# A change to a kernel

A Trainium2 kernel in raw Bass. Each change is traced through the code before it is run; then its result is given, and at the end why.

## The inputs

From the reference program:

~~~python
kernel_name = 'mk_conv_preact_d2_conv_nchw512_9b6a3e'
_drawn_inputs = setup_inputs
def setup_inputs(seed: int = 0):
    np.random.seed(seed)
    _w = jnp.asarray
    def _rec_inputs():
        import jax
        import jax.numpy as jnp
        _gk = jax.random.key(seed)
        x = -0.000125 + 0.9999 * jax.random.normal(jax.random.fold_in(_gk, 1), (16, 512, 64, 64), jnp.float32)
        return x
    x = _rec_inputs()
    def _L0_conv_setup():
        import jax, jax.numpy as jnp
        import numpy as np
        THRESHOLD = 0.625
        key = jax.random.key(seed)
        k1, k2 = jax.random.split(key)
        x = jax.random.normal(k1, (16, 512, 64, 64), dtype=jnp.float32)
        negative_dict = 0.02 * jax.random.truncated_normal(k2, -2.0, 2.0, (512, 512), dtype=jnp.float32)
        return {'x': x, 'negative_dict': negative_dict}
    _L0_conv_all = _L0_conv_setup()
    _L0_conv_in = {k: v for k, v in _L0_conv_all.items() if k in ('negative_dict', )}
    del _L0_conv_all
    def _L1_conv_setup():
        import jax, jax.numpy as jnp
        import numpy as np
        from jax import lax
        B, C, H, W = (32, 512, 56, 56)
        CO = 512
        EPS = 1e-05
        def binarize(x):
            xc = jnp.clip(x, -1.0, 1.0)
            return xc + lax.stop_gradient(jnp.sign(x) - xc)
        def batchnorm(y, g, b, m, v):
            inv = g * lax.rsqrt(v + EPS)
            return y * inv[None, :, None, None] + (b - m * inv)[None, :, None, None]
        key = jax.random.key(seed)
        ks = jax.random.split(key, 11)
        return {'x': jax.random.normal(ks[0], (B, C, H, W), dtype=jnp.float32), 'w_dw': jax.random.normal(ks[1], (C, 1, 3, 3), dtype=jnp.float32), 'w_pw': jax.random.normal(ks[2], (CO, C, 1, 1), dtype=jnp.float32), 'g1': jax.random.uniform(ks[3], (C,), dtype=jnp.float32), 'b1': jax.random.normal(ks[4], (C,), dtype=jnp.float32), 'm1': jax.random.normal(ks[5], (C,), dtype=jnp.float32), 'v1': jax.random.uniform(ks[6], (C,), dtype=jnp.float32), 'g2': jax.random.uniform(ks[7], (CO,), dtype=jnp.float32), 'b2': jax.random.normal(ks[8], (CO,), dtype=jnp.float32), 'm2': jax.random.normal(ks[9], (CO,), dtype=jnp.float32), 'v2': jax.random.uniform(ks[10], (CO,), dtype=jnp.float32)}
    _L1_conv_all = _L1_conv_setup()
    _L1_conv_in = {k: v for k, v in _L1_conv_all.items() if k in ('w_dw', 'w_pw', 'g1', 'b1', 'm1', 'v1', 'g2', 'b2', 'm2', 'v2', )}
    del _L1_conv_all
    return {
        "x": x,
        "L0_conv_negative_dict": _L0_conv_in["negative_dict"],
        "L1_conv_w_dw": _L1_conv_in["w_dw"],
        "L1_conv_w_pw": _L1_conv_in["w_pw"],
        "L1_conv_g1": _L1_conv_in["g1"],
        "L1_conv_b1": _L1_conv_in["b1"],
        "L1_conv_m1": _L1_conv_in["m1"],
        "L1_conv_v1": _L1_conv_in["v1"],
        "L1_conv_g2": _L1_conv_in["g2"],
        "L1_conv_b2": _L1_conv_in["b2"],
        "L1_conv_m2": _L1_conv_in["m2"],
        "L1_conv_v2": _L1_conv_in["v2"],
    }
def setup_inputs(seed=0):
    import zlib
    import numpy as np
    out = dict(_drawn_inputs(seed))
    spreads = {}
    factors = {'L1_conv_b2': 2.703}
    for name, (base, spread) in spreads.items():
        noise = np.random.default_rng([zlib.crc32(name.encode()), seed]).standard_normal(out[name].shape)
        drawn = base * np.exp(spread * noise) if base else spread * noise
        out[name] = jnp.asarray(drawn.astype(out[name].dtype))
    for name, factor in factors.items():
        out[name] = (out[name] * factor).astype(out[name].dtype)
    return out
~~~

## The kernel

This version passes the check below. Parts that the changes do not touch are left out, as marked.

~~~python
import concourse.bass as bass
from concourse import mybir
from contextlib import ExitStack
FP32 = mybir.dt.float32
FP16 = mybir.dt.float16
BF16 = mybir.dt.bfloat16
FP8 = mybir.dt.float8e4
U32 = mybir.dt.uint32
I32 = mybir.dt.int32
ALU = mybir.AluOpType
ACT = mybir.ActivationFunctionType
AX = mybir.AxisListType
P = 128
NI, C, H, W = 16, 512, 64, 64
PIX = H * W
KC = C // P
NB = 8
ROWS = H // NB
BP = PIX // NB
NT = BP // P
ND = 512
GROUP = C // 32
GN_EPS = 1e-5
BN_EPS = 1e-5
G_SCALE = 16.0
D_SCALE = 64.0
SQ_SCALE = 0.25
# ... lines 28 to 33 stand in the diff
    engine.wait_ge(sem, value)
def wait_apart(engine, begun, *waits):
    waits = [(sem, value if isinstance(value, int) else engine.to_reg(value)) for sem, value in waits]
    engine.wait_ge(begun, 1)
    for sem, value in waits:
        at_least(engine, sem, value)
def conv_net(nc, x, dic, w_dw, w_pwT, bn, out):
# ... lines 41 to 44 left out
    with ctx:
        def sb(name, shape, dt):
            return ctx.enter_context(nc.sbuf_tensor(name, shape, dt))
        def pb(name, shape, dt):
            return ctx.enter_context(nc.psum_tensor(name, shape, dt))
        def sem(name):
            return ctx.enter_context(nc.semaphore(name))
        X = sb("X", [P, 2, KC, PIX], FP32)
        g_ring = sb("g_ring", [P, 2, BP], FP32)
        g_hi = sb("g_hi", [P, 2, KC, BP], FP16)
        g_lo = sb("g_lo", [P, 2, KC, BP], FP16)
        sq_ring = sb("sq_ring", [P, 2, BP], FP32)
        sq_sum = sb("sq_sum", [P, BP], FP32)
        sq_hi = sb("sq_hi", [P, 2, BP], FP16)
# ... lines 59 to 72 stand in the diff
        top_at = sb("top_at", [P, 2, NT, 8], U32)
        n2 = sb("n2", [P, 2, NT], FP32)
        q_min = sb("q_min", [P, NT], FP32)
        taken = sb("taken", [P, NT], FP32)
        kept = sb("kept", [P, 2, NT], BF16)
# ... lines 78 to 84 left out
        var = sb("var", [P, KC], FP32)
# ... lines 86 to 93 left out
        neg_mean = sb("neg_mean", [P, KC], FP32)
        wd = sb("wd", [P, KC, 9], FP32)
        wds = sb("wds", [P, KC, 9], FP32)
        bnv = sb("bnv", [P, 8, KC], FP32)
        bn_a = sb("bn_a", [P, 2, KC], FP32)
        bn_r = sb("bn_r", [P, 2, KC], FP32)
        bn_q = sb("bn_q", [P, 2, KC], FP32)
# ... lines 101 to 106 stand in the diff
        d_q = sb("d_q", [P, KC], FP32)
        d_s = sb("d_s", [P, KC], FP32)
        sim = [pb(f"sim{i}", [P, ND], FP32) for i in range(2)]
        back = pb("back", [P, BP], FP32)
        misc = pb("misc", [P, BP], FP32)
        dwp = [pb(f"dwp{i}", [P, BP], FP32) for i in range(2)]
        pwp = [pb(f"pwp{i}", [P, BP], FP32) for i in range(2)]
        dict_rows = rows[:, 0]
        unit_rows = rows[:, 1]
        pw_raw = X[:, 1, 0, 0:KC * C].rearrange("p (k n) -> p k n", k=KC)
        zero_row = g_ring[0:1, 0, :]
        loaded = [sem(f"loaded{b}") for b in range(NB)]
        stored = [sem(f"stored{b}") for b in range(NB)]
        const_in = sem("const_in")
        begun = sem("begun")
# ... lines 122 to 124 left out
        pool_setup = sem("pool_setup")
# ... lines 126 to 131 left out
        stat = sem("stat")
        stat_bn = sem("stat_bn")
        stat_mm = sem("stat_mm")
# ... lines 135 to 148 left out
        kept_ok = sem("kept_ok")
        back_ok = sem("back_ok")
        gsel_ok = sem("gsel_ok")
        sel_ok = sem("sel_ok")
        x1_ok = sem("x1_ok")
# ... lines 154 to 160 stand in the diff
        out_ok = sem("out_ok")
        def px(b):
# ... lines 163 to 194 stand in the diff
                period(p, 1, True)
                period(p + 1, 0, True)
            period(NI - 1, 1, False)
            period(NI, 0, False)
            for b in range(NB):
                sp.wait_ge(stored[b], 16 * NI)
        @block.gpsimd
        def _(pool):
            pool.memset(g_ring[:, 0, :], 0.0).then_inc(zero_ok, 1)
            pool.sem_inc(begun, 1)
            pool.memset(ident[:], 0.0).then_inc(id_ok, 1)
            pool.memset(group_mean[:], 1.0 / GROUP).then_inc(id_ok, 1)
            pool.memset(ones16[:], 1.0).then_inc(pool_setup, 1)
            pool.memset(plane[:], 0.0).then_inc(pool_setup, 1)
            pool.wait_ge(id_ok, 2)
            pool.affine_select(out=ident[:], in_=ident[:], compare_op=ALU.not_equal, fill=1.0, base=0,
                               pattern=[[-1, P]], channel_multiplier=1).then_inc(id_ok, 1)
            gv = group_mean[:].rearrange("p (a c) -> p a c", c=GROUP)
            pool.affine_select(out=gv, in_=gv, compare_op=ALU.is_ge, fill=0.0, base=0,
                               pattern=[[-GROUP, P // GROUP], [0, GROUP]],
# ... lines 215 to 220 stand in the diff
            def prepare(p, b):
                s = b % 2
                def add_squares(k):
                    pool.wait_ge(sq_ok, cnt(p, b, KC, k + 1))
                    at_least(pool, acc, cnt(p, b, 5, k - 1))
                    pool.tensor_tensor(sq_sum[:], sq_ring[:, 0] if k == 1 else sq_sum[:],
                                       sq_ring[:, k % 2], ALU.add).then_inc(acc, 1)
                for k in range(KC):
                    pool.wait_ge(g_ok, cnt(p, b, KC, k + 1))
                    pool.wait_ge(hi_ok, cnt(p, b, KC, k + 1))
                    pool.tensor_tensor(g_lo[:, s, k], g_ring[:, k % 2], g_hi[:, s, k],
                                       ALU.subtract).then_inc(lo_ok, 1)
# ... lines 233 to 236 left out
                wait_apart(pool, begun, (acc, cnt(p, b, 5, 3)))
                pool.tensor_copy(sq_hi[:, s], sq_sum[:]).then_inc(acc, 1)
                pool.wait_ge(acc, cnt(p, b, 5, 4))
                pool.tensor_tensor(sq_lo[:, s], sq_sum[:], sq_hi[:, s], ALU.subtract).then_inc(acc, 1)
            def gather(p, b):
                s = b % 2
                wait_apart(pool, begun, (pick, cnt(p, b, 4, 4)),
# ... lines 244 to 257 left out
            with pool.Fori(0, NI // 2 - 1) as pair:
                p = pair * 2 + 1
# ... lines 260 to 263 left out
        def _(act):
            a = nc.scalar
            act.wait_ge(const_in, 16 * 11)
            for k in range(KC):
                a.activation(X[:, 1, 1, px(k)], dict_rows[:, k], ACT.Square,
                             accum_out=d_n2[:, k:k + 1]).then_inc(act_setup, 1)
            a.activation(wds[:], wd[:], ACT.Sign).then_inc(act_setup, 1)
            a.activation(pw[:], pw_raw, ACT.Sign, saturate=False).then_inc(act_setup, 1)
# ... lines 272 to 278 left out
            def root_of_variance(p):
                act.wait_ge(stat, p * STAT_STEPS + 4)
                a.activation(root[:], var[:], ACT.Sqrt).then_inc(stat_root, 1)
            def high(p, half, b, k):
                s = b % 2
                at_least(act, sim_ok, cnt(p, b - 1, NT))
                a.activation(g_hi[:, s, k], X[:, half, k, px(b)], ACT.Identity,
                             bias=aff_g[:, 1, k:k + 1], scale=aff_g[:, 0, k:k + 1]).then_inc(hi_ok, 1)
            def square(p, half, b, k):
                if k >= 2:
                    act.wait_ge(acc, cnt(p, b, 5, 1))
                else:
                    at_least(act, acc, cnt(p, b - 1, 5, 3))
                a.activation(sq_ring[:, k % 2], X[:, half, k, px(b)], ACT.Square,
                             bias=aff_q[:, 1, k:k + 1], scale=aff_q[:, 0, k:k + 1]).then_inc(sq_ok, 1)
            def g_again(p, half, b, k):
# ... lines 295 to 332 stand in the diff
                        high(p, half, 0, k)
                        square(p, half, 0, k)
                for b in range(NB):
                    ahead = match and b + 1 < NB
                    for t in range(NT):
                        if ahead and t < 2:
                            high(p, half, b + 1, 2 * t)
                            high(p, half, b + 1, 2 * t + 1)
                        if ahead and t in (0, 2):
                            square(p, half, b + 1, t)
                            square(p, half, b + 1, t + 1)
                        if match:
# ... lines 345 to 370 stand in the diff
                p = pair * 2 + 1
                period(p, 1, True, True)
                period(p + 1, 0, True, True)
            period(NI - 1, 1, True, True)
            period(NI, 0, False, True)
        @block.vector
        def _(dve):
# ... lines 378 to 380 left out
            v.tensor_scalar(bn_a[:], eps_in, BN_EPS, None, ALU.add).then_inc(dve_setup, 1)
# ... lines 382 to 384 left out
            def then(ins):
                steps[0] += 1
                ins.then_inc(own, 1)
                dve.wait_ge(own, steps[0])
            then(v.reciprocal(d_q[:], d_r[:]))
            then(v.tensor_tensor(d_q[:], d_n2[:], d_q[:], ALU.mult))
            then(v.tensor_tensor(d_s[:], d_q[:], d_r[:], ALU.add))
            then(v.reciprocal(d_s[:], d_s[:]))
            for k in range(KC):
                last = v.tensor_scalar(unit_rows[:, k], dict_rows[:, k], d_s[:, k:k + 1], 2 * D_SCALE,
                                       ALU.mult, ALU.mult)
            last.then_inc(dve_setup, 1)
            dve.wait_ge(act_roots, 2)
            then(v.reciprocal(bn_q[:], bn_r[:]))
            then(v.tensor_tensor(bn_q[:], bn_a[:], bn_q[:], ALU.mult))
            then(v.tensor_tensor(bn_s[:], bn_q[:], bn_r[:], ALU.add))
# ... lines 401 to 408 stand in the diff
                    last = v.tensor_scalar(diag[:, k, tap], ident16[:], wds[:, k, tap:tap + 1], None,
                                           ALU.mult, saturate=False)
            last.then_inc(dve_setup, 1)
            for k in range(KC):
                dve.wait_ge(act_split, k + 1)
                v.tensor_tensor(dT_lo[:, k], sim[k % 2][:], dT_hi[:, k], ALU.subtract).then_inc(dve_split, 1)
            dve.wait_ge(act_setup, KC + 2)
            v.memset(x_sums[:], 0.0).then_inc(dve_setup, 2)
            v.memset(q_min[:], 0.0).then_inc(out_ok, 2)
            def chunk_stats(p, half, b, k):
                wait_apart(dve, begun, (loaded[b], 16 * (p + 1)))
                v.bn_stats(bn6[:, k, b, :], X[:, half, k, px(b)]).then_inc(stat_bn, 1)
            def group_means(p):
                n = p * STAT_STEPS
                wait_apart(dve, begun, (stat_bn, NB * KC * (p + 1)))
                for k in range(KC):
                    ins = v.bn_aggr(mv[:, k, :], bn6[:, k, :, :])
                ins.then_inc(stat, 1)
            def group_spread(p):
                n = p * STAT_STEPS
                dve.wait_ge(stat, n + 1)
                dve.wait_ge(stat_mm, 2 * p + 1)
                v.tensor_copy(gm[:], misc[:, 0:KC])
                v.tensor_tensor(dev[:], mv[:, :, 0], misc[:, 0:KC], ALU.subtract).then_inc(stat, 1)
                dve.wait_ge(stat, n + 2)
# ... lines 434 to 443 stand in the diff
                dve.wait_ge(stat_own, 4 * p + 2)
                v.tensor_tensor(quot[:], var[:], quot[:], ALU.mult).then_inc(stat, 1)
                dve.wait_ge(stat, n + 5)
                v.tensor_tensor(std[:], quot[:], root[:], ALU.add).then_inc(stat, 1)
                dve.wait_ge(stat, n + 6)
                v.reciprocal(dev[:], std[:]).then_inc(stat_own, 1)
                dve.wait_ge(stat_own, 4 * p + 3)
                v.tensor_scalar(aff[:, 0, :], dev[:], 2.0, None, ALU.mult).then_inc(stat, 1)
                dve.wait_ge(stat, n + 7)
                v.scalar_tensor_tensor(aff[:, 1, :], gm[:], -1.0, aff[:, 0, :], ALU.mult,
                                       ALU.mult).then_inc(stat_own, 1)
                dve.wait_ge(stat_own, 4 * p + 4)
                v.tensor_scalar(aff_g[:], aff[:], G_SCALE, None, ALU.mult).then_inc(stat, 1)
                v.tensor_scalar(aff_q[:], aff[:], SQ_SCALE, None, ALU.mult).then_inc(stat, 1)
                dve.wait_ge(stat, n + 9)
            def norm_chunk(p, half, b, k):
                at_least(dve, lo_ok, cnt(p, b, KC, k - 1))
                v.tensor_scalar(g_ring[:, k % 2], X[:, half, k, px(b)], gm[:, k:k + 1],
                                aff_g[:, 0, k:k + 1], ALU.subtract, ALU.mult).then_inc(g_ok, 1)
            def take_norm(p, b):
                dve.wait_ge(norm_ok, cnt(p, b, 1, 1))
                v.tensor_copy(n2[:, b % 2], misc[:, 0:NT]).then_inc(norm_used, 1)
            def top(p, b, t):
                wait_apart(dve, begun, (sim_ok, cnt(p, b, NT, t + 1)))
                v.max(tops[:, b % 2, t], sim[t % 2][:]).then_inc(top_ok, 1)
            def where(p, b, t):
                wait_apart(dve, begun, (top_ok, cnt(p, b, NT, t + 1)))
                v.max_index(top_at[:, b % 2, t], tops[:, b % 2, t], sim[t % 2][:]).then_inc(top_used, 1)
            def choose(p, b):
# ... lines 473 to 476 left out
                v.scalar_tensor_tensor(q_min[:], m, 0.0, m, ALU.min, ALU.mult).then_inc(pick, 1)
                dve.wait_ge(pick, cnt(p, b, 4, 1))
                v.scalar_tensor_tensor(taken[:], q_min[:], Q_FACTOR, n2[:, s], ALU.mult,
                                       ALU.is_lt).then_inc(pick, 1)
                dve.wait_ge(pick, cnt(p, b, 4, 2))
                v.tensor_scalar(kept[:, s], taken[:], -1.0, 1.0, ALU.mult, ALU.add).then_inc(pick, 1)
                v.scalar_tensor_tensor(row_at[:, s], top_at[:, s, :, 0], 1.0, taken[:], ALU.add,
                                       ALU.mult).then_inc(pick, 1)
            def keep(p, half, b, k):
                wait_apart(dve, begun, (kept_ok, cnt(p, b, 1, 1)),
                                       (gsel_ok, cnt(p, b, KC, k + 1)),
                                       (back_ok, cnt(p, b, KC, k + 1)))
                v.copy_predicated(back[:], misc[:].bitcast(I32), g_sel[:, k % 2]).then_inc(sel_ok, 1)
            def residual(p, half, b, k):
                dve.wait_ge(sel_ok, cnt(p, b, KC, k + 1))
# ... lines 492 to 525 stand in the diff
                        past, k = (b - 2, t + 1) if t < 3 else (b - 1, 0)
                        if match:
                            top(p, b, t)
                        if ahead:
                            norm_chunk(p, half, b + 1, 2 * t)
                        if match:
                            where(p, b, t)
                        if match and t == 3:
                            take_norm(p, b)
                            choose(p, b)
                        if ahead:
# ... lines 537 to 582 stand in the diff
                period(p, 1, True, True, True)
                period(p + 1, 0, True, True, True)
            period(NI - 1, 1, True, True, False)
            period(NI, 0, False, True, False)
# ... lines 587 to 593 stand in the diff
                    pe.wait_ge(dve_split, k - 1)
                for n in range(KC):
                    last = t_.transpose(sim[k % 2][:, n * P:(n + 1) * P],
                                        unit_rows[:, n, k * P:(k + 1) * P], ident[:])
                last.then_inc(pe_setup, 1)
            pe.wait_ge(dve_split, KC)
            pe.wait_ge(dve_setup, 6)
            def means(p):
                pe.wait_ge(stat, p * STAT_STEPS + 1)
                t_.matmul(misc[:, 0:KC], group_mean[:], mv[:, :, 0], start=True,
                          stop=True).then_inc(stat_mm, 1)
            def spreads(p):
                pe.wait_ge(stat, p * STAT_STEPS + 3)
                t_.matmul(misc[:, KC:2 * KC], group_mean[:], spread[:], start=True,
                          stop=True).then_inc(stat_mm, 1)
            def norms(p, b):
                s = b % 2
                pe.wait_ge(acc, cnt(p, b, 5, 5))
                at_least(pe, sel_ok, cnt(p, b - 1, KC))
                if b == 0:
                    pe.wait_ge(stat, p * STAT_STEPS + 4)
                for t in range(NT):
                    px_t = slice(t * P, (t + 1) * P)
                    t_.matmul(misc[:, t:t + 1], sq_hi[:, s, px_t], ones16[:], start=True, stop=False)
                    last = t_.matmul(misc[:, t:t + 1], sq_lo[:, s, px_t], ones16[:], start=False,
                                     stop=True)
                last.then_inc(norm_ok, 1)
            def products(p, b, t):
# ... lines 622 to 625 left out
                at_least(pe, top_used, cnt(p, b, NT, t - 1))
                px_t = slice(t * P, (t + 1) * P)
                for k in range(KC):
                    t_.matmul(sim[t % 2][:], g_hi[:, s, k, px_t], dT_hi[:, k], start=(k == 0), stop=False)
                    t_.matmul(sim[t % 2][:], g_hi[:, s, k, px_t], dT_lo[:, k], start=False, stop=False)
                    last = t_.matmul(sim[t % 2][:], g_lo[:, s, k, px_t], dT_hi[:, k], start=False,
                                     stop=(k == KC - 1))
                last.then_inc(sim_ok, 1)
            def spread_kept(p, b):
                s = b % 2
                pe.wait_ge(pick, cnt(p, b, 4, 3))
                at_least(pe, sel_ok, cnt(p, b, KC))
                pe.wait_ge(norm_used, cnt(p, min(b + 1, NB - 1), 1, 1))
                for t in range(NT):
                    last = t_.matmul(misc[:, t * P:(t + 1) * P],
                                     kept[:, s, t:t + 1].to_broadcast([P, P]), ident16[:],
                                     start=True, stop=True)
                last.then_inc(kept_ok, 1)
            def transpose_back(p, b, k):
                s = b % 2
                if k == 0:
                    spread_kept(p, b)
                    pe.wait_ge(gathered[s], p * (16 * NT * NB // 2) + 16 * NT * (b // 2 + 1))
                at_least(pe, x1_ok, cnt(p, b, KC, k))
                for t in range(NT):
                    last = t_.transpose(back[:, t * P:(t + 1) * P], rows[:, s, t, k * P:(k + 1) * P],
                                        ident[:])
                last.then_inc(back_ok, 1)
            def stream_mean(p):
# ... lines 655 to 689 stand in the diff
                        past, k = (b - 2, t + 1) if t < 3 else (b - 1, 0)
                        if match:
# ... lines 692 to 716 stand in the diff
                period(p, True, True)
                period(p + 1, True, True)
            period(NI - 1, True, True)
            period(NI, False, True)
def kernel(**inputs):
# ... lines 722 to 727 left out
    for name, value in inputs.items():
# ... lines 729 to 731 left out
        elif a.shape == (C,):
# ... lines 733 to 737 left out
    out = nc.dram_tensor("out_0", (NI, C, H, W), FP32, kind="ExternalOutput").ap()
# ... lines 739 to 743 left out
~~~

## The check

Each version is built for the chip and then run in the instruction-level simulator with its race detector on. The run must end, and the outputs must be finite and agree with the reference within bounds. A version can fail by a data race, a semaphore race, a deadlock, NaN or inf, wrong values, a read of memory that it has not written, or a refusal by the build. The simulator fills memory that was never written with NaN and refuses most reads of bytes that still belong to an earlier tile.

## Change 1, to the kernel above

~~~diff
--- before.py
+++ after.py
@@ -28,6 +28,18 @@
 SIM_LIMIT = 1.0 - 2.0 * 0.625
 Q_FACTOR = SQ_SCALE ** 2 / (SIM_LIMIT * G_SCALE * D_SCALE) ** 2
 STAT_STEPS = 9
+NU = NB // 2
+HR = H // 2
+BASE = 64.0
+ROUND = 1.5 * 2 ** 23 * BASE
+CS = NU * KC
+HEAD, TAIL = 6, 12
+ORDER = [u + h * NU for u in range(NU) for h in range(2)]
+BODY = {(0, 1): 6, (1, 1): 7, (2, 1): 8, (4, 1): 9, (5, 1): 10, (6, 1): 11}
+STATS = {(1, 0): 0, (1, 2): 1, (2, 0): 2, (2, 2): 3, (3, 0): 4, (3, 2): 5, (4, 0): 6, (4, 2): 7,
+         (6, 0): 8, (6, 2): 9, (7, 0): 10, (7, 2): 11}
+TAIL_BACK = [[(NB - 2, 1)], [(NB - 2, 2)], [(NB - 2, 3)], [(NB - 1, 0)], [(NB - 1, 1)], [(NB - 1, 2)],
+             [(NB - 1, 3)]]
 def at_least(engine, sem, value):
     if isinstance(value, int) and value <= 0:
         return
@@ -59,14 +71,19 @@
         sq_lo = sb("sq_lo", [P, 2, BP], FP16)
         g_sel = sb("g_sel", [P, 2, BP], FP32)
         rows = sb("rows", [P, 2, NT, C], FP32)
-        plane = sb("plane", [P, KC, H + 2, W + 2], FP8)
-        mid = sb("mid", [P, 2, KC, BP], FP8)
+        plane = sb("plane", [P, KC, ROWS + 2, W + 2], BF16)
+        seam = sb("seam", [P, KC, W], BF16)
+        halves = sb("halves", [P, 2, 2, ROWS + 1, W], FP8)
+        edge = sb("edge", [P, KC, W], FP8)
+        lower = sb("lower", [P, 2, BP], BF16)
+        mid = sb("mid", [P, 2, KC, 2, BP], FP8)
         dT_hi = sb("dT_hi", [P, KC, ND], FP16)
         dT_lo = sb("dT_lo", [P, KC, ND], FP16)
         pw = sb("pw", [P, KC, C], FP8)
         diag = sb("diag", [P, KC, 9, P], FP8)
         ident = sb("ident", [P, P], FP32)
         ident16 = sb("ident16", [P, P], BF16)
+        minus16 = sb("minus16", [P, P], BF16)
         group_mean = sb("group_mean", [P, P], FP32)
         ones16 = sb("ones16", [P, 1], FP16)
         tops = sb("tops", [P, 2, NT, 8], FP32)
@@ -101,6 +118,7 @@
         bn_s = sb("bn_s", [P, 2, KC], FP32)
         bn_i = sb("bn_i", [P, 2, KC], FP32)
         bn_m = sb("bn_m", [P, 2, KC], FP32)
+        bn_lower = sb("bn_lower", [P, KC], FP32)
         bn_b = sb("bn_b", [P, 2, KC], FP32)
         d_n2 = sb("d_n2", [P, KC], FP32)
         d_r = sb("d_r", [P, KC], FP32)
@@ -154,7 +172,11 @@
         mean_step = sem("mean_step")
         mean_mm = sem("mean_mm")
         sign_ok = sem("sign_ok")
+        pack_ok = sem("pack_ok")
+        carried = sem("carried")
         dw_ok = sem("dw_ok")
+        lower_ok = sem("lower_ok")
+        upper_ok = sem("upper_ok")
         mid_ok = sem("mid_ok")
         pw_ok = sem("pw_ok")
         y_ok = sem("y_ok")
@@ -163,32 +185,41 @@
             return slice(b * BP, (b + 1) * BP)
         def cnt(p, b, per, i=0):
             return p * (NB * per) + (b * per + i)
+        def rows_of(u):
+            return (u * ROWS + (u > 0), min((u + 1) * ROWS + 1, HR))
+        def plane_rows(u, k, r0, r1):
+            top = u * ROWS - 1
+            return plane[:, k, r0 - top:r1 - top, 1:1 + W]
         block = ctx.enter_context(nc.Block())
         @block.sync
         def _(sp):
             def load(p, half, b):
                 sp.dma_start(X[:, half, :, px(b)], x_v[p, :, :, px(b)]).then_inc(loaded[b], 16)
-            def store(p, half, b):
-                at_least(sp, out_ok, 2 + cnt(p, b, KC, KC))
+            def store(p, half, u, h):
+                b = u + h * NU
+                sp.wait_ge(out_ok, 2 + p * (2 * CS) + (2 * KC * u + KC * (h + 1)))
                 sp.dma_start(o_v[p, :, :, px(b)], X[:, half, :, px(b)]).then_inc(stored[b], 16)
             def period(p, half, more):
-                for b in range(NB):
-                    store(p - 1, 1 - half, b)
-                    if more:
-                        at_least(sp, stored[b], 16 * p)
-                        load(p + 1, 1 - half, b)
-            for b in range(NB):
-                load(0, 0, b)
+                for u in range(NU):
+                    store(p - 1, 1 - half, u, 0)
+                    store(p - 1, 1 - half, u, 1)
+                    for b in (u, u + NU):
+                        if more:
+                            at_least(sp, stored[b], 16 * p)
+                            load(p + 1, 1 - half, b)
             sp.dma_start(dict_rows, dic.rearrange("(k n) c -> n k c", n=P)).then_inc(const_in, 16)
             sp.dma_start(pw_raw, w_pwT.rearrange("(k c) n -> c k n", c=P)).then_inc(const_in, 16)
             sp.dma_start(wd[:], w_dw.rearrange("(k c) o i j -> c k (o i j)", c=P)).then_inc(const_in, 16)
             for i, v in enumerate(bn):
                 sp.dma_start(bnv[:, i, :], v).then_inc(const_in, 16)
+            for b in ORDER:
+                load(0, 0, b)
             sp.dma_start(table[1:ND + 1, :], dic).then_inc(table_in, 16)
             sp.wait_ge(zero_ok, 1)
             sp.dma_start(table[0:1, :], zero_row).then_inc(table_in, 16)
             sp.wait_ge(dve_setup, 6)
-            for b in range(NB):
+            for i, b in enumerate(ORDER):
+                sp.wait_ge(stat_bn, KC * (i + 1))
                 load(1, 1, b)
             with sp.Fori(0, NI // 2 - 1) as pair:
                 p = pair * 2 + 1
@@ -215,6 +246,7 @@
                                channel_multiplier=1).then_inc(id_ok, 1)
             pool.wait_ge(id_ok, 4)
             pool.tensor_copy(ident16[:], ident[:]).then_inc(pool_setup, 1)
+            pool.tensor_scalar(minus16[:], ident[:], -1.0, None, ALU.mult).then_inc(pool_setup, 1)
             pool.affine_select(out=gv, in_=gv, compare_op=ALU.is_ge, fill=0.0, base=GROUP - 1,
                                pattern=[[GROUP, P // GROUP], [0, GROUP]],
                                channel_multiplier=-1).then_inc(pool_setup, 1)
@@ -295,38 +327,52 @@
                 at_least(act, sel_ok, cnt(p, b, KC, k - 1))
                 a.activation(g_sel[:, k % 2], X[:, half, k, px(b)], ACT.Identity,
                              bias=aff[:, 1, k:k + 1], scale=aff[:, 0, k:k + 1]).then_inc(gsel_ok, 1)
-            def signs(q, half, b, k):
-                wait_apart(act, begun, (mean_step, 2 * q + 2 if b == 0 and k == 0 else 0))
-                a.activation(plane[:, k, 1 + b * ROWS:1 + (b + 1) * ROWS, 1:1 + W],
-                             X[:, half, k, px(b)].rearrange("p (h w) -> p h w", w=W),
-                             ACT.Sign, bias=neg_mean[:, k:k + 1], scale=1.0,
-                             saturate=False).then_inc(sign_ok, 1)
-            def mids(q, b, k):
-                wait_apart(act, begun, (dw_ok, cnt(q, b, KC, k + 1)),
-                                       (pw_ok, cnt(q, b - 1, KC) if b >= 2 else 0))
-                a.activation(mid[:, b % 2, k], dwp[k % 2][:], ACT.Sign, bias=bn_b[:, 0, k:k + 1],
-                             scale=bn_i[:, 0, k:k + 1], saturate=False).then_inc(mid_ok, 1)
-            def second_norm(q, b, k):
-                act.wait_ge(pw_ok, cnt(q, b, KC, k + 1))
-                a.activation(pwp[k % 2][:], pwp[k % 2][:], ACT.Identity, bias=bn_b[:, 1, k:k + 1],
-                             scale=bn_i[:, 1, k:k + 1]).then_inc(y_ok, 1)
-            def after_taps(q, i):
-                mids(q, i // KC, i % KC)
-                if i >= KC:
-                    second_norm(q, i // KC - 1, i % KC)
+            def signs(q, half, i):
+                u, k = i // KC, i % KC
+                r0, r1 = rows_of(u)
+                wait_apart(act, begun,
+                           (mean_step, 2 * q + 2 if i == 0 else 0),
+                           (pack_ok, q * CS + i - 1 if i >= 2 else 0))
+                norm = dict(func=ACT.Sign, bias=neg_mean[:, k:k + 1], scale=1.0, saturate=False)
+                if u == 0:
+                    a.activation(edge[:, k], X[:, half, k, (HR - 1) * W:HR * W], **norm)
+                for h in range(2):
+                    ins = a.activation(
+                        halves[:, i % 2, h, 0:r1 - r0],
+                        X[:, half, k, (h * HR + r0) * W:(h * HR + r1) * W].rearrange("p (r w) -> p r w", w=W),
+                        **norm)
+                ins.then_inc(sign_ok, 1)
+            def mids(q, i, h):
+                u, k = i // KC, i % KC
+                wait_apart(act, begun,
+                           (lower_ok if h else upper_ok, q * CS + i + 1),
+                           (pw_ok, q * 2 * CS + 2 * KC * (u - 1) if u >= 2 else 0))
+                a.activation(mid[:, u % 2, k, h], lower[:, i % 2] if h else dwp[i % 2][:], ACT.Sign,
+                             bias=bn_b[:, 0, k:k + 1],
+                             scale=bn_lower[:, k:k + 1] if h else bn_i[:, 0, k:k + 1],
+                             saturate=False).then_inc(mid_ok, 1)
+            def second_norm(q, u, m):
+                n = m % KC
+                act.wait_ge(pw_ok, q * 2 * CS + (2 * KC * u + m + 1))
+                a.activation(pwp[m % 2][:], pwp[m % 2][:], ACT.Identity, bias=bn_b[:, 1, n:n + 1],
+                             scale=bn_i[:, 1, n:n + 1]).then_inc(y_ok, 1)
+            def conv_step(q, old, i):
+                u, k = i // KC, i % KC
+                if i + 1 < CS:
+                    signs(q, old, i + 1)
+                mids(q, i, 1)
+                if u:
+                    second_norm(q, u - 1, 2 * k)
+                mids(q, i, 0)
+                if u:
+                    second_norm(q, u - 1, 2 * k + 1)
             def period(p, half, match, conv):
                 q, old = p - 1, 1 - half
-                if conv:
-                    for i in range(KC):
-                        after_taps(q, i)
-                        signs(q, old, 2, i)
-                    for k in range(KC):
-                        if match and k == 3:
-                            root_of_variance(p)
-                        after_taps(q, KC + k)
-                        signs(q, old, 3, k)
-                elif match:
-                    root_of_variance(p)
+                for i in range(HEAD):
+                    if match and i == HEAD - 1:
+                        root_of_variance(p)
+                    if conv:
+                        conv_step(q, old, i)
                 if match:
                     act.wait_ge(stat, p * STAT_STEPS + 9)
                     for k in range(KC):
@@ -345,26 +391,23 @@
                             past, k = (b - 2, t + 2) if t < 2 else (b - 1, t - 2)
                             if past >= 0:
                                 g_again(p, half, past, k)
-                        if conv and t % 2:
-                            after_taps(q, 2 * KC + 2 * b + t // 2)
-                        if conv and t == 2:
-                            signs(q, old, 4 + b // 2, 2 * (b % 2))
-                            signs(q, old, 4 + b // 2, 2 * (b % 2) + 1)
-                for i in range(2 * KC):
-                    if match and i < KC:
-                        g_again(p, half, NB - 2 + i // 2, (i + 2) % KC)
-                    if conv:
-                        after_taps(q, (NB - 2) * KC + i)
-                    if match and KC <= i < KC + 2:
-                        g_again(p, half, NB - 1, i - 2)
+                        if conv and (b, t) in BODY:
+                            conv_step(q, old, BODY[b, t])
+                ahead = [pair for back in TAIL_BACK[1:] for pair in back] + [None]
+                for n in range(len(TAIL_BACK)):
+                    if match and ahead[n]:
+                        g_again(p, half, *ahead[n])
+                    if conv and TAIL + n < CS:
+                        conv_step(q, old, TAIL + n)
+                    elif conv:
+                        second_norm(q, NU - 1, 2 * (TAIL + n - CS))
+                        second_norm(q, NU - 1, 2 * (TAIL + n - CS) + 1)
                 if conv:
-                    for k in range(KC):
-                        second_norm(q, NB - 1, k)
+                    second_norm(q, NU - 1, 2 * KC - 2)
+                    second_norm(q, NU - 1, 2 * KC - 1)
                 if match:
-                    for k in range(KC):
-                        signs(p, half, 0, k)
-                        signs(p, half, 1, k)
-            act.wait_ge(pool_setup, 4)
+                    signs(p, half, 0)
+            act.wait_ge(pool_setup, 5)
             act.wait_ge(dve_setup, 5)
             period(0, 0, True, False)
             with act.Fori(0, NI // 2 - 1) as pair:
@@ -401,8 +444,9 @@
             then(v.reciprocal(bn_s[:], bn_s[:]))
             then(v.scalar_tensor_tensor(bn_i[:], bnv[:, 0:5:4, :], 2.0, bn_s[:], ALU.mult, ALU.mult))
             then(v.tensor_tensor(bn_m[:], bnv[:, 2:7:4, :], bn_i[:], ALU.mult))
+            v.tensor_scalar(bn_lower[:], bn_i[:, 0, :], 1.0 / BASE, None, ALU.mult)
             v.tensor_tensor(bn_b[:], bnv[:, 1:6:4, :], bn_m[:], ALU.subtract).then_inc(dve_setup, 1)
-            dve.wait_ge(pool_setup, 4)
+            dve.wait_ge(pool_setup, 5)
             dve.wait_ge(act_setup, KC + 1)
             for k in range(KC):
                 for tap in range(9):
@@ -434,10 +478,11 @@
                 v.tensor_tensor(dev2[:], dev[:], dev[:], ALU.mult).then_inc(stat_own, 1)
                 dve.wait_ge(stat_own, 4 * p + 1)
                 v.tensor_tensor(spread[:], dev2[:], mv[:, :, 1], ALU.add).then_inc(stat, 1)
+            def group_variance(p):
+                dve.wait_ge(stat_mm, 2 * p + 2)
+                v.tensor_scalar(var[:], misc[:, KC:2 * KC], GN_EPS, None, ALU.add).then_inc(stat, 1)
             def group_scale(p):
                 n = p * STAT_STEPS
-                dve.wait_ge(stat_mm, 2 * p + 2)
-                v.tensor_scalar(var[:], misc[:, KC:2 * KC], GN_EPS, None, ALU.add).then_inc(stat, 1)
                 dve.wait_ge(stat, n + 4)
                 dve.wait_ge(stat_root, p + 1)
                 v.reciprocal(quot[:], root[:]).then_inc(stat_own, 1)
@@ -492,34 +537,67 @@
                 xv = X[:, half, k, px(b)]
                 v.scalar_tensor_tensor(xv, back[:], 1.0, xv, ALU.mult, ALU.add,
                                        accum_out=x_sums[:, k, b:b + 1]).then_inc(x1_ok, 1)
-            def finish(q, half, b, k):
-                dve.wait_ge(y_ok, cnt(q, b, KC, k + 1))
-                xv = X[:, half, k, px(b)]
-                v.tensor_tensor(xv, pwp[k % 2][:], xv, ALU.add).then_inc(out_ok, 1)
+            def pack(q, i):
+                u, k = i // KC, i % KC
+                r0, r1 = rows_of(u)
+                up, low = halves[:, i % 2, 0, 0:r1 - r0], halves[:, i % 2, 1, 0:r1 - r0]
+                wait_apart(dve, begun,
+                           (sign_ok, q * CS + i + 1),
+                           (carried, q * (CS - KC) + (i - KC + 1) if u else 0),
+                           (pack_ok, q * CS + k + 1 if u == NU - 1 else 0))
+                if u == 0:
+                    v.tensor_scalar(plane_rows(0, k, -1, 0), edge[:, k:k + 1], BASE, None, ALU.mult)
+                    v.tensor_scalar(seam[:, k:k + 1], low[:, 0:1], 1.0, None, ALU.mult)
+                if u == NU - 1:
+                    v.tensor_scalar(plane_rows(u, k, HR, HR + 1), seam[:, k:k + 1], 1.0, None, ALU.mult)
+                v.scalar_tensor_tensor(plane_rows(u, k, r0, r1), low, BASE, up, ALU.mult,
+                                       ALU.add).then_inc(pack_ok, 1)
+            def carry(i):
+                k = i % KC
+                v.tensor_scalar(plane[:, k, 0:2], plane[:, k, ROWS:ROWS + 2], 1.0, None,
+                                ALU.mult).then_inc(carried, 1)
+            def round_lower(q, i):
+                dve.wait_ge(dw_ok, q * CS + i + 1)
+                if i >= 2:
+                    dve.wait_ge(mid_ok, 2 * (q * CS + i - 1))
+                v.tensor_scalar(lower[:, i % 2], dwp[i % 2][:], ROUND, ROUND, ALU.add,
+                                ALU.subtract).then_inc(lower_ok, 1)
+                if i < CS - KC:
+                    carry(i)
+            def finish(q, half, u, m):
+                dve.wait_ge(y_ok, q * 2 * CS + (2 * KC * u + m + 1))
+                xv = X[:, half, m % KC, px(u + m // KC * NU)]
+                v.tensor_tensor(xv, pwp[m % 2][:], xv, ALU.add).then_inc(out_ok, 1)
+            def conv_step(q, old, i):
+                u, k = i // KC, i % KC
+                round_lower(q, i)
+                if i + 1 < CS:
+                    pack(q, i + 1)
+                if u:
+                    finish(q, old, u - 1, 2 * k)
+                    finish(q, old, u - 1, 2 * k + 1)
+            def numbered_stats(p, half, n):
+                chunk_stats(p, half, ORDER[n // KC], n % KC)
             def period(p, half, match, conv, stats):
                 q, old = p - 1, 1 - half
-                if match and conv:
-                    for b in (NB - 2, NB - 1):
-                        for k in range(KC):
-                            chunk_stats(p, half, b, k)
-                if match:
-                    group_means(p)
                 if conv:
-                    finish(q, old, 0, 0)
-                if match:
-                    group_spread(p)
-                if conv:
-                    finish(q, old, 0, 1)
-                    finish(q, old, 0, 2)
+                    pack(q, 0)
+                for i in range(HEAD):
+                    if match and i == HEAD - 1:
+                        group_variance(p)
+                    if conv:
+                        conv_step(q, old, i)
+                    if match and conv and i < 3:
+                        for n in range(5 * KC + i * KC, 6 * KC + i * KC):
+                            numbered_stats(p, half, n)
+                    if match and i == 2:
+                        group_means(p)
+                    if match and i == 3:
+                        group_spread(p)
                 if match:
                     group_scale(p)
-                    norm_chunk(p, half, 0, 0)
-                    norm_chunk(p, half, 0, 1)
-                if conv:
-                    finish(q, old, 0, 3)
-                if match:
-                    norm_chunk(p, half, 0, 2)
-                    norm_chunk(p, half, 0, 3)
+                    for k in range(KC):
+                        norm_chunk(p, half, 0, k)
                 for b in range(NB):
                     for t in range(NT):
                         ahead = match and b + 1 < NB and t < 2
@@ -537,46 +615,51 @@
                             norm_chunk(p, half, b + 1, 2 * t + 1)
                         if match and past >= 0:
                             keep(p, half, past, k)
-                        if conv and t % 2:
-                            i = KC + 2 * b + t // 2
-                            finish(q, old, i // KC, i % KC)
-                        if stats and t % 2 == 0 and b:
-                            i = 2 * (b - 1) + t // 2
-                            chunk_stats(p + 1, old, i // KC, i % KC)
+                        if conv and (b, t) in BODY:
+                            conv_step(q, old, BODY[b, t])
+                        if stats and (b, t) in STATS:
+                            numbered_stats(p + 1, old, STATS[b, t])
                         if match and past >= 0:
                             residual(p, half, past, k)
-                for i in range(2 * KC):
-                    past, k = (NB - 2, i + 1) if i < KC - 1 else (NB - 1, i - KC)
-                    if match and i != KC - 1:
-                        keep(p, half, past, k)
-                    if conv:
-                        finish(q, old, NB - 3 + i // KC, i % KC)
-                    if match and i != KC - 1:
-                        residual(p, half, past, k)
-                    if stats and i < 6:
-                        n = 3 * KC + 2 + i
-                        chunk_stats(p + 1, old, n // KC, n % KC)
+                for n, back_now in enumerate(TAIL_BACK):
+                    if match:
+                        for past, k in back_now:
+                            keep(p, half, past, k)
+                    if conv and TAIL + n < CS:
+                        round_lower(q, TAIL + n)
+                    if match:
+                        for past, k in back_now:
+                            residual(p, half, past, k)
+                    if conv and TAIL + n < CS:
+                        if TAIL + n + 1 < CS:
+                            pack(q, TAIL + n + 1)
+                        finish(q, old, NU - 2, 2 * n)
+                        finish(q, old, NU - 2, 2 * n + 1)
+                    elif conv:
+                        finish(q, old, NU - 1, 2 * (TAIL + n - CS))
+                        finish(q, old, NU - 1, 2 * (TAIL + n - CS) + 1)
+                    if stats and n in (1, 2):
+                        numbered_stats(p + 1, old, 3 * KC + 2 * (n - 1))
+                        numbered_stats(p + 1, old, 3 * KC + 2 * (n - 1) + 1)
                 if match:
                     dve.wait_ge(x1_ok, cnt(p, NB, KC))
-                    at_least(dve, sign_ok, NB * KC * p)
+                    at_least(dve, sign_ok, CS * p)
                     v.reduce_sum(x_sum[:], x_sums[:], AX.X).then_inc(mean_step, 1)
                 if conv:
-                    for k in range(KC - 1):
-                        finish(q, old, NB - 1, k)
+                    finish(q, old, NU - 1, 2 * KC - 2)
                 if match:
                     dve.wait_ge(mean_mm, p + 1)
                     v.tensor_scalar(neg_mean[:], misc[:, 0:KC], -1.0 / PIX, None,
                                     ALU.mult).then_inc(mean_step, 1)
                 if conv:
-                    finish(q, old, NB - 1, KC - 1)
+                    finish(q, old, NU - 1, 2 * KC - 1)
                 if stats:
-                    for k in range(KC):
-                        chunk_stats(p + 1, old, NB - 3, k)
+                    for n in range(4 * KC, 5 * KC):
+                        numbered_stats(p + 1, old, n)
             stat_own = sem("stat_own")
             dve.wait_ge(table_in, 32)
-            for b in range(NB):
-                for k in range(KC):
-                    chunk_stats(0, 0, b, k)
+            for n in range(NB * KC):
+                numbered_stats(0, 0, n)
             period(0, 0, True, False, True)
             with dve.Fori(0, NI // 2 - 1) as pair:
                 p = pair * 2 + 1
@@ -587,7 +670,7 @@
         @block.tensor
         def _(pe):
             t_ = nc.tensor
-            pe.wait_ge(pool_setup, 4)
+            pe.wait_ge(pool_setup, 5)
             pe.wait_ge(dve_setup, 2)
             for k in range(KC):
                 if k >= 2:
@@ -655,35 +738,44 @@
                 pe.wait_ge(mean_step, 2 * p + 1)
                 t_.matmul(misc[:, 0:KC], group_mean[:], x_sum[:], start=True,
                           stop=True).then_inc(mean_mm, 1)
-            def depthwise(q, b, k):
-                needed = 2 * (k + 1) if b == 0 else min((b + 1) * KC + k + 1, NB * KC)
-                wait_apart(pe, begun, (sign_ok, q * NB * KC + needed),
-                                      (mid_ok, cnt(q, b, KC, k - 1) if b or k >= 2 else 0))
+            def depthwise(q, i):
+                k = i % KC
+                wait_apart(pe, begun,
+                           (pack_ok, q * CS + i + 1),
+                           (mid_ok, 2 * (q * CS + i - 1) if i >= 2 else 0))
                 for tap in range(9):
                     dy, dx = tap // 3, tap % 3
-                    last = t_.matmul(dwp[k % 2][:], diag[:, k, tap],
-                                     plane[:, k, b * ROWS + dy:b * ROWS + dy + ROWS, dx:dx + W],
+                    last = t_.matmul(dwp[i % 2][:], diag[:, k, tap],
+                                     plane[:, k, dy:dy + ROWS, dx:dx + W],
                                      start=(tap == 0), stop=(tap == 8))
                 last.then_inc(dw_ok, 1)
-            def pointwise(q, b, n):
-                wait_apart(pe, begun, (mid_ok, cnt(q, b, KC, KC) if n == 0 else 0),
-                                      (out_ok, cnt(q, b, KC, n + 1)))
+            def take_lower_off(q, i):
+                pe.wait_ge(lower_ok, q * CS + i + 1)
+                t_.matmul(dwp[i % 2][:], minus16[:], lower[:, i % 2], start=False, stop=True,
+                          skip_group_check=True).then_inc(upper_ok, 1)
+            def pointwise(q, u, m):
+                n = m % KC
+                wait_apart(pe, begun, (mid_ok, 2 * (q * CS + KC * (u + 1)) if m == 0 else 0),
+                                      (out_ok, q * 2 * CS + (2 * KC * u + m + 1)))
                 for k in range(KC):
-                    last = t_.matmul(pwp[n % 2][:], pw[:, k, n * P:(n + 1) * P], mid[:, b % 2, k],
-                                     start=(k == 0), stop=(k == KC - 1))
+                    last = t_.matmul(pwp[m % 2][:], pw[:, k, n * P:(n + 1) * P],
+                                     mid[:, u % 2, k, m // KC], start=(k == 0), stop=(k == KC - 1))
                 last.then_inc(pw_ok, 1)
-            def taps(q, i):
-                depthwise(q, i // KC, i % KC)
-                if i >= KC:
-                    pointwise(q, i // KC - 1, i % KC)
+            def conv_step(q, i):
+                u, k = i // KC, i % KC
+                depthwise(q, i)
+                if u:
+                    pointwise(q, u - 1, 2 * k)
+                    pointwise(q, u - 1, 2 * k + 1)
+                take_lower_off(q, i)
             def period(p, match, conv):
                 q = p - 1
-                for i in range(2 * KC):
+                for i in range(HEAD):
                     if conv:
-                        taps(q, i)
-                    if match and i == KC:
+                        conv_step(q, i)
+                    if match and i == 3:
                         means(p)
-                    if match and i == KC + 1:
+                    if match and i == 4:
                         spreads(p)
                 for b in range(NB):
                     for t in range(NT):
@@ -692,25 +784,25 @@
                             products(p, b, t)
                         if match and t == 3:
                             norms(p, b)
-                        if conv and t % 2:
-                            taps(q, 2 * KC + 2 * b + t // 2)
                         if match and past >= 0:
                             transpose_back(p, past, k)
-                for i in range(2 * KC):
-                    if conv:
-                        taps(q, (NB - 2) * KC + i)
-                    if match and i != KC - 1:
-                        if i < KC:
-                            transpose_back(p, NB - 2, i + 1)
-                        else:
-                            transpose_back(p, NB - 1, i - KC)
+                        if conv and (b, t) in BODY:
+                            conv_step(q, BODY[b, t])
+                for n, back_now in enumerate(TAIL_BACK):
+                    if match:
+                        for past, k in back_now:
+                            transpose_back(p, past, k)
+                    if conv and TAIL + n < CS:
+                        conv_step(q, TAIL + n)
+                    elif conv:
+                        pointwise(q, NU - 1, 2 * (TAIL + n - CS))
+                        pointwise(q, NU - 1, 2 * (TAIL + n - CS) + 1)
                 if conv:
-                    for n in range(KC - 1):
-                        pointwise(q, NB - 1, n)
+                    pointwise(q, NU - 1, 2 * KC - 2)
                 if match:
                     stream_mean(p)
                 if conv:
-                    pointwise(q, NB - 1, KC - 1)
+                    pointwise(q, NU - 1, 2 * KC - 1)
             period(0, True, False)
             with pe.Fori(0, NI // 2 - 1) as pair:
                 p = pair * 2 + 1
~~~

### Trace

1. The hunks, in order.
   - Constants: NU=4, HR=32, CS=16, HEAD=6, TAIL=12, ORDER=[0,4,1,5,2,6,3,7], and the BODY, STATS and TAIL_BACK schedules.
   - Buffers: `plane` shrinks to 10 rows of BF16. `seam`, `halves`, `edge`, `lower`, `minus16` and `bn_lower` are new, and `mid` gains a half dimension.
   - Semaphores: `pack_ok`, `carried`, `lower_ok` and `upper_ok` are new.
   - SP: stores and loads go by pairs (u, u+4), and the first loads of item 1 wait on `stat_bn`.
   - Pool: `minus16`, and `pool_setup` goes to 5.
   - ACT: `signs`, `mids`, `second_norm`, `conv_step`, and a new period schedule.
   - DVE: `bn_lower`, split `group_variance`, `pack`, `carry`, `round_lower`, `finish`, and moved statistics.
   - PE: `depthwise` over the window, `take_lower_off` into `dwp`, `pointwise` by pairs.

2. Setup counts. `pool_setup` receives ones16, plane, ident16, minus16 and the last group_mean select, which is 5. The ACT, DVE and PE waits all say 5. `minus16` reads `ident` after `id_ok` 4. `bn_lower` carries no increment, but `bn_b` follows it on the DVE queue and does. The Trainium skill's page on PSUM states that the VectorE queue is strict FIFO. This part closes.

3. Do the window indices stay inside `plane` and `halves`? `rows_of` gives (0,9), (9,17), (17,25), (25,32). With top = 8u-1 these are plane rows 1..9, 2..9, 2..9 and 2..8. For u=3, `plane_rows(u, k, HR, HR + 1)` is row 9. `halves` has 9 rows and at most 9 are used. `carry` moves rows 8..9 to 0..1, and the next top is 8 higher, so the content matches.

4. Arithmetic. A packed pixel is 64·low + up, at most 65 in magnitude, exact in BF16. Nine taps with sign weights give 64L+U with |U|≤9. ROUND is 1.5·2^29, where the fp32 spacing is 64, so add then subtract yields 64L. |64L|≤576 is also exact in BF16. `take_lower_off` has `start=False` on the bank whose bits the taps set. The PSUM page says such a matmul adds where the bit is set, so U remains. `bn_lower` divides the scale by 64. The values agree.

5. Do reuses of `dwp`, `lower`, `halves` and `plane` race?
   - `depthwise(i)` waits `mid_ok` 2(16q+i-1), which is both halves of i-2. `round_lower(i)` has the same wait.
   - `mids(q, i, 0)` waits `upper_ok`, so PE has also read `lower`.
   - `signs(i)` waits `pack_ok` 16q+i-1, so pack i-2 is over.
   - `pack(i)` for u≥1 waits `carried` 12q+i-3, which covers carry i-4, and `dw_ok` for i-4 was met in `round_lower`.
   
   Each reuse closes.

6. `X` under `finish`. `finish(u=0)` first runs in step 4, by which time DVE has waited for signs 0..5. Those include row 8 and the edge row 31. Signs of u=1 read rows 9..16, outside chunk 0. This closes.

7. Head of a period. `group_means` comes at i=2 after statistics 20..31, `means` on PE after step 3, and `group_spread` on DVE after step 3. `spreads` follows PE step 4, and `group_variance` precedes DVE step 5. ACT takes the root before its step 5. No cycle is found here.

8. Do the statistics of the next item wait for a load that can already be issued? Take period 1 on DVE (match, conv and stats true, q=0). HEAD runs `conv_step` 0..5. `finish(q, old, u - 1, 2 * k)` and its partner run from step 4 on: step 4 gives m=0,1 and step 5 gives m=2,3. BODY has (0,1):6, giving m=4,5, and (1,1):7, giving m=6,7.

9. STATS has (1,0):0. At b=1, t=0 DVE runs `numbered_stats(p + 1, old, 0)`, which is `chunk_stats(2, 0, 0, 0)`. Its wait is `(loaded[b], 16 * (p + 1))` with item 2: `loaded[0]` ≥ 48. Loads of chunk 0 issued so far are items 0 and 1, so 32. The third is `load(2, 0, 0)` in SP's period 1.

10. SP's period 1 at u=0 runs `store(0, 0, 0, 0)`, which waits `out_ok` ≥ 2+0+0+4 = 6. It then runs `store(p - 1, 1 - half, u, 1)`, which waits ≥ 2+0+0+8 = 10, and only after that come the loads for b in (0, 4). `out_ok` starts at 2 from the `q_min` memset. Before (1,0) the finishes m=0..5 raise it to 8. The value 10 needs m=6 and m=7, issued in DVE `conv_step(7)` at (1,1), after (1,0).

11. Could another path break this? `finish` is the only printed increment of `out_ok` besides the seed. DVE is one in-order stream, so `conv_step(7)` cannot pass the blocked statistics. SP is one stream too, so the load of chunk 0 cannot pass the wait of the h=1 store. The cycle is DVE at `loaded[0]` ≥ 48, SP at `out_ok` ≥ 10, and back to DVE. Timing does not alter it.

12. Period 0 is checked for the same trap. There conv is false and item 1's loads come from the initial SP loop. That loop waits only for `stat_bn` 4(i+1), which DVE supplies up to 32 before the period. STATS passes in period 0, so the first block is in period 1.

13. Remaining places. The tail counts hold: finishes for u=3 use m 0..5 in n=4..6, then 6 and 7. Statistics 12..15 and 16..19 complete the 20. The new operand pair, FP8 `diag` with BF16 `plane`, is one for which the Trainium skill does not state a prohibition. It leaves some build risk without showing a refusal.

14. The arithmetic and buffer reuse close, while the wait cycle of steps 8 to 11 is certain on every schedule once period 1 is reached. The forecast is a run that stops with DVE and SP waiting on each other.

Verdict before the run: it deadlocks (chance of passing: 4 in 100).

### Result

The version deadlocked.

~~~text
DeadlockException: Deadlock detected!
simulate(): machine quiescent with 9 timeline(s) still parked — deadlock:
  Core 0: DVE waits for SP, SP waits for DVE.
  The program has branches, so an instruction said to be still to come may never run.
  Core 0: DVE is stuck at I-5380 (BNStats, kernel.py:464): loaded0 (Sem100) is 32 and must be >= 48. SP I-127 (DMACopy, kernel.py:197) would add 16, but comes 4 instructions after I-13638, where SP is stuck; 1 more instruction would add to it.
  Core 0: SP is stuck at I-13638 (FusedRegOps, just before kernel.py:201): out_ok (Sem162) is 8 and must be >= 10. DVE I-5204 (TensorTensor, kernel.py:570) adds 1 on each pass of its loop, and DVE is stuck in that loop at I-5380; 127 more instructions would add to it.
  Core 0: ACT is stuck at I-2430 (Activation, kernel.py:350): lower_ok (Sem157) is 7 and must be >= 8. DVE I-5063 (TensorScalarPtr, kernel.py:563) adds 1 on each pass of its loop, and DVE is stuck in that loop at I-5380; 63 more instructions would add to it.
  Core 0: PL is stuck at I-856 (EventSemaphore, just before kernel.py:263): g_ok (Sem132) is 42 and must be >= 43. DVE I-5273 (TensorScalarPtr, kernel.py:506) adds 1 on each pass of its loop, and DVE is stuck in that loop at I-5380; 95 more instructions would add to it.
  Core 0: PE is s
~~~

## Trying a fix

Steps 9 to 11 found it: DVE's loaded0 32 against 48 is step 9's statistics, and SP's out_ok 8 against 10 is the h=1 store of step 10. Each load must directly follow its own chunk's store; this also frees chunk 1 at (6,0).

~~~diff
--- before.py
+++ after.py
@@ -202,7 +202,6 @@
             def period(p, half, more):
                 for u in range(NU):
-                    store(p - 1, 1 - half, u, 0)
-                    store(p - 1, 1 - half, u, 1)
                     for b in (u, u + NU):
+                        store(p - 1, 1 - half, u, b // NU)
                         if more:
                             at_least(sp, stored[b], 16 * p)
~~~

Chunk 0's load now needs `out_ok` 6, reached in `conv_step(5)` before (1,0). Chunk 4 needs step 7, before (3,0); chunk 1 needs step 9 at (4,1), before (6,0); chunks 5 and 2 are ready before their tail statistics. Each load still waits for its own `stored[b]`, and all sign reads precede `finish`. The remaining risk is a value or race fault in the later conv steps, which the stop hid; none shows in the code. Chance of passing: 87 in 100.

The patched version passed the check.

The run confirms that each load directly behind its chunk's store ends the cycle, and that no later fault fails the check; the patched version was not run on a chip. It cures the fault and keeps the pair schedule of stores. It gives up only issuing both stores of a pair before their loads. "Each load must directly follow" is too strong: moving the statistics later was another place to mend. That all sign reads precede `finish` holds only chunk by chunk: each chunk's sign reads come before its own finishes, while signs of later steps still run after the first finishes, on other chunks.

## Why change 1 failed

SP runs its stream in order, so a load sits behind every wait that SP meets before it. The values those waits need have to be produced before the producer itself waits for the load. The rule comes from the code.

Before the change, `period` on SP put each load right behind its own chunk's store, and DVE ran chunk 0's four finishes ahead of the first statistics at b = 1.

A chip would hang too (not run): the Trainium skill's page on debugging hangs lists unsatisfiable semaphore waits as a cause.

The trace in hindsight. The forecast was right, and steps 8 to 11 decided it: their counts and the pair DVE and SP are those of the message. Step 12 correctly places the first block in period 1.

Step 13 left open whether the build takes FP8 `diag` with BF16 `plane`. The result settles that, since the program was built and simulated. The patched version keeps those lines and the arithmetic of step 4, and met the bounds. No deciding step rested on left-out lines.

To carry over. When a change puts another wait ahead of a load on its queue, or moves the load's consumer or the producer of what such a wait counts, compare, for the first period in which they meet, the semaphore value each load sits behind with the value the consuming engine has produced before it waits for that load.
